# Transformer block with split-precision attention and a top-one routed expert layer

A Trainium2 kernel in raw Bass, and a series of changes to it. Each change is traced through the code, then its result is given.

The kernel normalises eight blocks of 512 tokens, runs sixteen-head attention on operands split into three bf16 parts, and adds the projected result to the residual. While the tensor, vector and scalar engines work through the score units of one block, the gpsimd engine normalises the previous block, computes row slots, and scatters finished rows into `routed`, sorted by expert. After all scatters, forty tiles of 128 rows run through the expert layer in trips of eight: the sync engine loads `rows`, the scalar and tensor engines do the two matmuls and the GELU, and the vector engine combines into two halves of `res`. Every four tiles the gpsimd engine turns `fstats` into scale and shift, the scalar engine writes `final`, and four indirect stores send it to `out`. Counting semaphores alone order the engines.

## The inputs

The reference program's inputs, by name, type and shape:

~~~text
L0_attn_z: float32 [8, 512, 128]
L0_attn_ln_w: float32 [128]
L0_attn_ln_b: float32 [128]
L0_attn_W_qkv: float32 [128, 384]
L0_attn_b_qkv: float32 [384]
L0_attn_W_proj: float32 [128, 128]
L0_attn_b_proj: float32 [128]
L0_ffn_gate_w: float32 [128, 8]
L0_ffn_gate_b: float32 [8]
L0_ffn_w1: float32 [8, 128, 512]
L0_ffn_b1: float32 [8, 512]
L0_ffn_w2: float32 [8, 512, 128]
L0_ffn_b2: float32 [8, 128]
~~~

## The kernel

This version passes the check below. Parts that the changes do not touch are left out, as marked.

~~~python
import concourse.bass as bass
from concourse import mybir
from contextlib import ExitStack
F32 = mybir.dt.float32
BF16 = mybir.dt.bfloat16
I32 = mybir.dt.int32
U32 = mybir.dt.uint32
ALU = mybir.AluOpType
ACT = mybir.ActivationFunctionType
AX = mybir.AxisListType
P = 128
B, S, D = 8, 512, 128
H, DH = 16, 8
E, FF = 8, 512
QB = S // P
TILES = B * QB
GRP = 4
NG = H // GRP
UNITS = B * NG
PARTS = 3
ROWS = PARTS * PARTS * DH
KROWS = 96
HW = 32
EPS = 1e-5
SCALE = DH ** -0.5
ROW = D + 2
CAP = TILES * P + P
STEP = 8
NT = -(-(TILES + E - 1) // STEP) * STEP
GROUP = 4
FC = FF // P
B1 = FF
B2 = B1 + FC
WCOLS = B2 + D
PROJECT_AT = {(1, 1): 0, (1, 2): 1, (1, 3): 2, (2, 1): 3}
RESIDUAL_AT = {(1, 2): 0, (1, 3): 1, (2, 0): 2, (2, 2): 3}
FAR = 1 << 20
IN_RANGE = "the table is made of these values"
ROUND = 1.5 * 2.0 ** 23
def build(nc, z, ln_w, ln_b, w_qk, w_v, b_qk, b_v, w_proj, b_proj, gate_w, gate_b, w1, b1t, w2, b2, out):
    ctx = ExitStack()
    with ctx:
        def sb(name, shape, dt=F32):
            return ctx.enter_context(nc.sbuf_tensor(name, shape, dt))
        def sem(name):
            return ctx.enter_context(nc.semaphore(name))
        q_parts = nc.dram_tensor("q_parts", (B, PARTS * DH, H, S), BF16).ap()
        k_parts = nc.dram_tensor("k_parts", (B, 5 * DH, H, S), BF16).ap()
        routed = nc.dram_tensor("routed", (E * CAP, ROW), F32).ap()
# ... lines 50 to 116 left out
        chosen = spare[:, 0:GROUP * WCOLS].rearrange("p (k c) -> p k c", c=WCOLS)
        rows = spare[:, GROUP * WCOLS:GROUP * WCOLS + STEP * ROW].rearrange("p (k r) -> p k r", r=ROW)
        hidT = rest[:, 0]
        xT = rest[:, 1, 0, 0:2 * P].rearrange("p (k n) -> p k n", n=P)
        yb = rest[:, 1, 1, 0:2 * D].rearrange("p (k d) -> p k d", d=D)
        res = oT[:, 0:2].rearrange("p h (k d) -> p h k d", d=D)
        final = oT[:, 2:4].rearrange("p h (k d) -> p h k d", d=D)
        fstats = sb("fstats", [P, 2, GROUP, 6])
        fmean, fvar, frstd, fshift = (sb(n, [P, GROUP]) for n in ("fmean", "fvar", "frstd", "fshift"))
        out_number = sb("out_number", [P, 2, GROUP], I32)
        ps = ctx.enter_context(nc.psum_tensor("ps", [P, 8, 512], F32))
        MISC = 7
        names = """consts consts2 weights moe_weights ident_ok stat_link stat_ok ve_ok rstd_ok ones_in bv_ok
            bias_ok bias_added
            max_ok max_used nm_link nm_ok mT_ok mrow_ok pair_ok exp_ok vs_ok pv_ok pv_copied
            tr_ok rec_ok norm_ok oT_ok oT_copied proj_ok y_ok ystat_ok mom_link yrstd_ok x1_ok
            x1T_ok x1T_copied logits_ok lg_ok top_ok shifted_ok is_top_ok cand_ok found_ok onehot_ok ex_ok
            total_ok weight_ok ranks_ok ranks_copied place_link token_link token_ok slot_ok pads_ok
            link numbers_ok route_link table_ok routed_out
            later_zn later_twice later_zb later_zT later_znT later_q later_k later_qk_copied later_hi later_rest
            later_mid later_lo later_v
            chosen_ok xT_ok xTc_ok mm1_ok gelu_ok mm2_ok yb_ok res_ok fstat_ok
            fmom_link frstd_ok final_ok""".split()
        sm = {n: sem(n) for n in names}
        pr = {n: [sem(f"{n}{k}") for k in range(2)] for n in
              "zn_ok zT_ok znT_ok q_ok k_ok v_ok hi_ok rest_ok mid_ok lo_ok v_all_ok".split()}
        z_in = [sem(f"z_in{b}") for b in range(B)]
        rows_in = [sem(f"rows_in{k}") for k in range(STEP)]
        loaded = [sem(f"unit_loaded{g}") for g in range(NG)]
        mrow_in = [sem(f"mrow_in{g}") for g in range(NG)]
        parts_out = [sem(f"parts_out{k}") for k in range(2)]
        stored = [sem(f"stored{h}") for h in range(2)]
        LOAD = 16 * 7
        STORE = 16 * 3
        NP = 10
        block = ctx.enter_context(nc.Block())
        def rows_of(ob):
            return y_last if isinstance(ob, int) and ob == B - 1 else y_sb
        def heads(rows_):
            return rows_[:, :].rearrange("p (o n) -> p o n", o=1).to_broadcast([PARTS, GRP, S])
        def moments(eng, st, mean, var, sem_, before):
            sq, dif, dd, both = (mom[:, k, :] for k in range(4))
            eng.tensor_tensor(sq, st[:, :, 2], st[:, :, 5], ALU.add).then_inc(sem_, 1)
            eng.tensor_tensor(dif, st[:, :, 1], st[:, :, 4], ALU.subtract).then_inc(sem_, 1)
            eng.tensor_tensor(both, st[:, :, 1], st[:, :, 4], ALU.add).then_inc(sem_, 1)
            eng.wait_ge(sem_, before + 3)
            eng.tensor_scalar(mean, both, 0.5, None, ALU.mult).then_inc(sem_, 1)
            eng.tensor_tensor(dd, dif, dif, ALU.mult).then_inc(sem_, 1)
            eng.wait_ge(sem_, before + 5)
            eng.tensor_scalar(dd, dd, 0.25, EPS, ALU.mult, ALU.add).then_inc(sem_, 1)
            eng.wait_ge(sem_, before + 6)
            eng.tensor_scalar(sq, sq, 1.0 / D, None, ALU.mult).then_inc(sem_, 1)
            eng.wait_ge(sem_, before + 7)
            eng.tensor_tensor(var, dd, sq, ALU.add).then_inc(sem_, 1)
        MOMENTS = 8
        @block.sync
        def _(sp):
# ... lines 174 to 176 left out
            for b in range(B):
                sp.dma_start(x_sb[:, QB * b:QB * (b + 1), :], zt[:, QB * b:QB * (b + 1), :]).then_inc(z_in[b], 16)
                if b == 1:
                    with nc.allow_non_contiguous_dma(reason="a few columns of parameters"):
                        for dst, src in ((ln_wc[:, :], col(ln_w)), (ln_bc[:, :], col(ln_b)),
# ... lines 182 to 184 left out
                                         (gw_sb[:, :], gate_w), (gb_sb[:, :], row(gate_b))):
                            sp.dma_start(dst, src).then_inc(sm["weights"], 16)
            def store_parts(b, par):
                sp.dma_start(q_parts[bass.ds(b, 1)].rearrange("o (t d) h n -> (o d h) t n", t=PARTS),
                             parts[:, par, 0]).then_inc(parts_out[par], 16)
                kd = k_parts[bass.ds(b, 1)].rearrange("o (t d) h n -> (o d h) t n", t=5)
                sp.dma_start(kd[:, 0:PARTS, :], parts[:, par, 1]).then_inc(parts_out[par], 16)
                sp.dma_start(kd[:, PARTS:5, :], parts[:, par, 1, 0:2]).then_inc(parts_out[par], 16)
            def load(b, g, parts_stored=None):
# ... lines 194 to 219 left out
            def slots(b, first, last, later, stored):
                for g in range(NG):
                    s = NG * b + g
                    if not (last and g > 0):
                        if not (first and g == 0):
                            sp.wait_ge(sm["pair_ok"], 2 * QB * s)
                        if g == 1 and first:
                            load(b + 1, 0, lambda: sp.wait_ge(parts_out[1], STORE))
                        elif g == 1:
                            load(b + 1, 0, lambda: sp.wait_ge(parts_out[0], STORE * (b + 1)))
                        else:
                            load(b + (g + 3) // NG, (g + 3) % NG)
                    if not (last and g == NG - 1):
                        mrow_out(s + 1, (g + 1) % NG)
                    if g == 0 and stored:
                        sp.wait_ge(sm["later_lo"], 2 * b)
                        store_parts(b + 1, 0)
# ... lines 237 to 249 left out
            def first_row(i):
                return nc.values_load(table[0:1, 0, bass.ds(i, 1)], engines=(mybir.EngineType.SP,), min_val=0,
                                      max_val=E * CAP - P, skip_runtime_bounds_check_because=IN_RANGE)
            def load_rows(k, at):
                sp.dma_start(rows[:, k, :], routed[bass.ds(at, P), :]).then_inc(rows_in[k], 16)
            sp.wait_ge(sm["table_ok"], 1)
            sp.wait_ge(sm["routed_out"], 16 * (TILES + E))
            for k in range(STEP):
                load_rows(k, first_row(k))
            with sp.Fori(0, NT // STEP - 1) as r:
                for k in range(STEP):
                    at = first_row(STEP * (r + 1) + k)
                    sp.wait_ge(sm["fstat_ok"], STEP * r + k + 1)
                    load_rows(k, at)
            for h in range(2):
                sp.wait_ge(stored[h], 16 * NT // 2)
        @block.gpsimd
        def _(pool):
            pool.memset(ident[:, :], 0.0).then_inc(sm["ident_ok"], 1)
            pool.memset(ones_b[:, :], 1.0).then_inc(sm["ident_ok"], 1)
            pool.memset(half[:, :], -0.5)
            pool.wait_ge(sm["ident_ok"], 2)
            pool.affine_select(out=ident[:, :], in_=ident[:, :], compare_op=ALU.not_equal, fill=1.0, base=0,
                               pattern=[[-1, P]], channel_multiplier=1).then_inc(sm["ident_ok"], 1)
            pool.affine_select(out=below[:, :], in_=ones_b[:, :], compare_op=ALU.is_gt, fill=0.0, base=0,
# ... lines 275 to 277 left out
            def rstd_of(b):
                r = slice(QB * b, QB * (b + 1))
                pool.wait_ge(sm["stat_ok"], b + 1)
                pool.tensor_scalar(ve[:, r], mv[:, r, 1], EPS, None, ALU.add).then_inc(sm["ve_ok"], 1)
                pool.wait_ge(sm["ve_ok"], b + 1)
                pool.tensor_tensor(rstd[:, r], ve[:, r], half[:, :], ALU.pow).then_inc(sm["rstd_ok"], 1)
            rstd_of(0)
            rstd_of(1)
            for side in range(2):
                for par in range(2):
                    pool.wait_ge(pr["mid_ok"][par], side + 1)
                    pool.tensor_tensor(parts[:, par, side, 2], rest[:, par, side], parts[:, par, side, 1],
                                       ALU.subtract).then_inc(pr["lo_ok"][par], 1)
            pool.memset(token[:, :], 0.0)
            for at, pat, start, ch in ((0, [[CAP, E]], 0, 0), (E, [[-1, E]], E, 0), (2 * E, [[0, 1]], 0, 1),
                                       (2 * E + 1, [[P, NT]], 0, 0), (2 * E + 1 + NT, [[1, NT]], 0, 0)):
                pool.iota(numbers[:, at:at + pat[0][1]], pattern=pat, base=start, channel_multiplier=ch)\
                    .then_inc(sm["consts2"], 1)
            pool.iota(token_i[:, :], pattern=[[P, QB]], base=0, channel_multiplier=1).then_inc(sm["consts2"], 1)
            pool.wait_ge(sm["consts2"], 6)
            pool.tensor_copy(numbers_f[:, :], numbers[:, :]).then_inc(sm["numbers_ok"], 1)
            pool.tensor_copy(token[:, :], token_i[:, :]).then_inc(sm["numbers_ok"], 1)
            pool.memset(pad_row[:, 0:D + 1], 0.0)
            pool.memset(pad_row[:, D + 1:ROW].bitcast(I32), FAR).then_inc(sm["numbers_ok"], 1)
            pool.wait_ge(sm["numbers_ok"], 3)
            pool.tensor_copy(base[:, QB, :], numbers_f[:, 0:E]).then_inc(sm["ranks_copied"], 1)
            pool.tensor_copy(y_sb[:, :, D + 1].bitcast(I32), token[:, :]).then_inc(sm["token_ok"], 1)
            def values(b, g):
                src = v_all[:, QB * b:QB * (b + 1), GRP * DH * g:GRP * DH * (g + 1)]
                pool.tensor_copy(vs[:, g, :, :, 0:DH], src.rearrange("p c (j d) -> p c j d", d=DH))\
                    .then_inc(sm["vs_ok"], 1)
# ... lines 309 to 315 left out
            def later_zn(a):
                if a > 0:
                    pool.wait_ge(sm["later_zT"], a)
                for t in range(QB):
                    n = QB * (a + 2) + t
                    last = pool.tensor_scalar(zn[:, 0, t, :], x_sb[:, n, :], mv[:, n, 0:1], rstd[:, n:n + 1],
                                              ALU.subtract, ALU.mult)
                last.then_inc(sm["later_zn"], 1)
            def twice(a):
                xb = x_sb[:, QB * (a + 2):QB * (a + 3), :]
                pool.wait_ge(sm["later_zn"], a + 1)
                pool.tensor_tensor(xb, xb, xb, ALU.add).then_inc(sm["later_twice"], 1)
                pool.wait_ge(sm["later_twice"], a + 1)
                pool.tensor_tensor(xb, xb, bp_sb[:, :].rearrange("p (o d) -> p o d", o=1)
                                   .to_broadcast([P, QB, D]), ALU.add).then_inc(sm["later_zb"], 1)
            def later_rests(a):
                for side in range(2):
                    pool.wait_ge(sm["later_hi"], 2 * a + side + 1)
                    pool.tensor_tensor(rest[:, 1, side], rest[:, 0, side], parts[:, 0, side, 0],
                                       ALU.subtract).then_inc(sm["later_rest"], 1)
            def later_lows(a):
                for side in range(2):
                    pool.wait_ge(sm["later_mid"], 2 * a + side + 1)
                    pool.tensor_tensor(parts[:, 0, side, 2], rest[:, 1, side], parts[:, 0, side, 1],
                                       ALU.subtract).then_inc(sm["later_lo"], 1)
            def x1_of(ob):
                y = rows_of(ob)
                pool.wait_ge(sm["yrstd_ok"], ob + 1)
                for t in range(QB):
                    last = pool.tensor_scalar(y[:, t, 0:D], y[:, t, 0:D], ymean[:, t:t + 1],
                                              yrstd[:, t:t + 1], ALU.subtract, ALU.mult)
                last.then_inc(sm["x1_ok"], 1)
            def split_maxima(v):
# ... lines 349 to 354 left out
                pool.wait_ge(sm["nm_link"], 3 * v + 1)
                pool.tensor_tensor(negm_r[:, :, :], m, hi, ALU.subtract).then_inc(sm["nm_link"], 1)
                pool.wait_ge(sm["nm_link"], 3 * v + 2)
                pool.tensor_copy(mid, negm_r[:, :, :]).then_inc(sm["nm_link"], 1)
                pool.wait_ge(sm["nm_link"], 3 * v + 3)
                pool.tensor_tensor(lo, negm_r[:, :, :], mid, ALU.subtract).then_inc(sm["nm_ok"], 1)
            def norm_of(ob):
                pool.wait_ge(sm["ystat_ok"], QB * (ob + 1))
                moments(pool, ystats, ymean[:, :], yvar[:, :], sm["mom_link"], MOMENTS * ob)
                pool.wait_ge(sm["mom_link"], MOMENTS * (ob + 1))
                pool.tensor_tensor(yrstd[:, :], yvar[:, :], half[:, :], ALU.pow).then_inc(sm["yrstd_ok"], 1)
            def route(ob):
                PL = QB + 7
                def link(op, n):
                    op.then_inc(sm["place_link"], 1)
                    pool.wait_ge(sm["place_link"], PL * ob + n)
                pool.wait_ge(sm["ranks_copied"], ob + 2)
                link(pool.tensor_copy(base[:, 0, :], base[:, QB, :]), 1)
                for t in range(QB):
                    link(pool.tensor_tensor(base[:, t + 1, :], base[:, t, :], ranks[:, 1, t, :], ALU.add), t + 2)
                link(pool.tensor_tensor(place[:, :, :], base[:, 0:QB, :], ranks[:, 0, :, :], ALU.add), QB + 2)
                link(pool.tensor_tensor(place[:, :, :], place[:, :, :], onehot[:, :, :], ALU.mult), QB + 3)
                for n, w in ((4, 4), (5, 2), (6, 1)):
                    link(pool.tensor_tensor(place[:, :, 0:w], place[:, :, 0:w], place[:, :, w:2 * w], ALU.add),
                         QB + n)
                link(pool.tensor_copy(slot[:, ob % 2, :], place[:, :, 0]), QB + 7)
                pool.wait_ge(sm["weight_ok"], ob + 1)
                pool.wait_ge(sm["x1_ok"], ob + 1)
                for t in range(QB):
                    pool.indirect_dma_start(routed[:, :], bass.IndirectOffsetOnAxis(ap=slot[:, ob % 2, t:t + 1], axis=0),
                                            rows_of(ob)[:, t, :], None).then_inc(sm["routed_out"], 16)
            def next_numbers(nb):
                pool.tensor_scalar(token[:, :], token[:, :], float(S), None, ALU.add)\
                    .then_inc(sm["token_link"], 1)
                if nb < B - 1:
                    pool.wait_ge(sm["routed_out"], 16 * QB * nb)
                pool.wait_ge(sm["token_link"], nb)
                pool.tensor_copy(rows_of(nb)[:, :, D + 1].bitcast(I32), token[:, :]).then_inc(sm["token_ok"], 1)
            def slots(b, first, last, later):
                for g in range(NG):
                    if not (last and g == NG - 1):
                        split_maxima(NG * b + g + 1)
                    if not (first and g == 0) and not (last and g > 0):
                        pool.wait_ge(sm["pv_ok"], QB * (NG * b + g))
                        values(b if g == 0 else b + 1, (g - 1) % NG)
                    if g == 0 and b > 1:
                        route(b - 2)
                        next_numbers(b - 1)
                    if g == 1 and later:
                        later_zn(b)
                    if g == 2:
                        if not first:
                            norm_of(b - 1)
                            x1_of(b - 1)
                        if later:
                            twice(b)
                    if g == 3 and later:
                        later_rests(b)
                        later_lows(b)
            split_maxima(0)
            for b in range(B):
                slots(b, b == 0, b == B - 1, b < B - 2)
            next_numbers(B - 1)
            route(B - 2)
            norm_of(B - 1)
            x1_of(B - 1)
            route(B - 1)
            pool.tensor_scalar(pad_slot[:, :], base[:, QB, :], numbers_f[:, 2 * E:2 * E + 1], None, ALU.add)\
                .then_inc(sm["pads_ok"], 1)
            pool.wait_ge(sm["pads_ok"], 1)
            for e in range(E):
                pool.indirect_dma_start(routed[:, :], bass.IndirectOffsetOnAxis(ap=pad_slot[:, e:e + 1], axis=0),
                                        pad_row[:, :], None).then_inc(sm["routed_out"], 16)
            def store(n):
                h = n % 2
                pool.wait_ge(sm["fstat_ok"], GROUP * (n + 1))
                moments(pool, fstats[:, h], fmean[:, :], fvar[:, :], sm["fmom_link"], (MOMENTS + 2) * n)
                pool.wait_ge(sm["fmom_link"], (MOMENTS + 2) * n + MOMENTS)
                pool.tensor_tensor(frstd[:, :], fvar[:, :], half[:, :], ALU.pow).then_inc(sm["fmom_link"], 1)
                pool.wait_ge(sm["fmom_link"], (MOMENTS + 2) * n + MOMENTS + 1)
                pool.tensor_tensor(fshift[:, :], fmean[:, :], frstd[:, :], ALU.mult).then_inc(sm["fmom_link"], 1)
                pool.wait_ge(sm["fmom_link"], (MOMENTS + 2) * (n + 1))
                pool.tensor_scalar(fshift[:, :], fshift[:, :], -1.0, None, ALU.mult).then_inc(sm["frstd_ok"], 1)
                pool.wait_ge(sm["final_ok"], n + 1)
                for k in range(GROUP):
                    pool.indirect_dma_start(
                        out[:, :], bass.IndirectOffsetOnAxis(ap=out_number[:, h, k:k + 1].bitcast(U32), axis=0),
                        final[:, h, k, :], None, bounds_check=TILES * P - 1, oob_is_err=False)\
                        .then_inc(stored[h], 16)
            for n in range(NT // GROUP):
                store(n)
        @block.vector
        def _(dve):
            V = nc.vector
            def z_stats(b):
                dve.wait_ge(z_in[b], 16)
                for t in range(QB):
                    V.bn_stats(zstats[:, QB * b + t, :], x_sb[:, QB * b + t, :]).then_inc(sm["stat_link"], 1)
                dve.wait_ge(sm["stat_link"], QB * b + QB)
                for t in range(QB):
                    last = V.bn_aggr(mv[:, QB * b + t, :], zstats[:, QB * b + t, :])
                last.then_inc(sm["stat_ok"], 1)
            def zn_of(b, k):
                for t in range(QB):
                    last = V.tensor_scalar(zn[:, k, t, :], x_sb[:, bass.ds(QB * b + t, 1), :]
                                           .rearrange("p o d -> p (o d)"), mv[:, bass.ds(QB * b + t, 1), 0],
                                           rstd[:, bass.ds(QB * b + t, 1)], ALU.subtract, ALU.mult)
                return last
            z_stats(0)
            z_stats(1)
            V.memset(zero_rows[:, :], 0.0).then_inc(sm["consts"], 1)
            V.memset(one_rows[:, :], 1.0).then_inc(sm["consts"], 1)
            for b in range(2):
                dve.wait_ge(sm["rstd_ok"], b + 1)
                zn_of(b, b).then_inc(pr["zn_ok"][b], 1)
            for t in (qs, ks):
                V.memset(t[64:KROWS, :, :, :].rearrange("p g j n -> p (g j n)").bitcast(U32), 0)\
                 .then_inc(sm["consts"], 1)
            dve.wait_ge(sm["weights"], 16 * NP)
            V.tensor_copy(bv_rep[:, :], bv_col[:, :].to_broadcast([P, P])).then_inc(sm["bv_ok"], 1)
            for side, name in ((0, "q_ok"), (1, "k_ok")):
                for par in range(2):
                    dve.wait_ge(pr[name][par], 1)
                    dve.wait_ge(pr["hi_ok"][par], side + 1)
                    V.scalar_tensor_tensor(
                        out=rest[:, par, side], in0=ps[:, 2 + 2 * side + par, :], scalar=b_qkc[:, side:side + 1],
                        in1=parts[:, par, side, 0], op0=ALU.add, op1=ALU.subtract).then_inc(pr["rest_ok"][par], 1)
            V.memset(vs[:, :, :, :, :], 0.0).then_inc(sm["link"], 1)
            dve.wait_ge(sm["link"], 1)
            V.memset(vs[:, :, :, :, DH:DH + 1], 1.0).then_inc(sm["consts"], 1)
            dve.wait_ge(sm["bias_ok"], 1)
            V.tensor_tensor(bp_sb[:, :], ps[:, 0, 0:D], bp_sb[:, :], ALU.add).then_inc(sm["bias_added"], 1)
            dve.wait_ge(sm["bias_added"], 1)
            for b in range(2):
                xb = x_sb[:, QB * b:QB * (b + 1), :]
                V.scalar_tensor_tensor(out=xb, in0=xb, scalar=2.0, in1=bp_sb[:, :]
                                       .rearrange("p (o d) -> p o d", o=1).to_broadcast([P, QB, D]),
                                       op0=ALU.mult, op1=ALU.add)
            z_stats(2)
            def maximum(v, par, j, qb):
                n = GRP * QB * v + QB * j + qb
                if j == 0 and qb == 0 and not (isinstance(v, int) and v < 2):
                    dve.wait_ge(sm["nm_ok"], v - 1)
                dve.wait_ge(sm["max_ok"], n + 1)
                V.tensor_reduce(negm[:, par, qb, j:j + 1], ps[:, 4 + qb % 2, :], AX.X, ALU.max, negate=True)\
                 .then_inc(sm["max_used"], 1)
            by_head = ps[:, MISC, :].rearrange("p (h c) -> p h c", c=HW)
            def row_sums(ob, qb):
                dve.wait_ge(sm["tr_ok"], QB * ob + qb + 1)
                if qb > 0:
                    dve.wait_ge(sm["norm_ok"], QB * ob + qb)
                V.reciprocal(rec[:, :], by_head[:, :, DH]).then_inc(sm["rec_ok"], 1)
            def normalise(ob, qb):
                o = by_head
                dve.wait_ge(sm["rec_ok"], QB * ob + qb + 1)
                V.tensor_tensor(o_sb[:, qb, :].rearrange("p (h d) -> p h d", d=DH), o[:, :, 0:DH],
                                rec[:, :].rearrange("p (h o) -> p h o", o=1).to_broadcast([P, H, DH]),
                                ALU.mult).then_inc(sm["norm_ok"], 1)
            def residual(ob, qb, y):
                t = QB * ob + qb
                dve.wait_ge(sm["proj_ok"], t + 1)
                V.tensor_tensor(y[:, qb, 0:D], ps[:, MISC, P:2 * P], x_sb[:, bass.ds(t, 1), :]
                                .rearrange("p o d -> p (o d)"), ALU.add).then_inc(sm["y_ok"], 1)
            def y_stats(ob, qb, y):
                dve.wait_ge(sm["y_ok"], QB * ob + qb + 1)
                V.bn_stats(ystats[:, qb, :], y[:, qb, 0:D]).then_inc(sm["ystat_ok"], 1)
            def over_tiles(a):
                return a.rearrange("p (o e) -> p o e", o=1).to_broadcast([P, QB, E])
            def over_experts(a):
                return a[:, :].rearrange("p (t o) -> p t o", o=1).to_broadcast([P, QB, E])
            rev = numbers_f[:, E:2 * E]
            def gate(ob, step):
                n = ob + 1
                if step == 0:
                    dve.wait_ge(sm["logits_ok"], n)
                    V.tensor_tensor(logits[:, :, :], ps[:, MISC, 0:QB * E].rearrange("p (t e) -> p t e", e=E),
                                    over_tiles(gb_sb[:, :]), ALU.add).then_inc(sm["lg_ok"], 1)
                if step == 1:
                    dve.wait_ge(sm["lg_ok"], n)
# ... lines 534 to 559 left out
            def slots(b, first, last, later):
                for g in range(NG):
                    s = NG * b + g
                    more = not (last and g >= 2)
                    for kc in range(QB):
                        for qb in range(QB):
                            if more:
                                maximum(s + 2, g % 2, kc, qb)
                            if first:
                                continue
                            if qb == 0 and (g, kc) in RESIDUAL_AT:
                                y_stats(b - 1, RESIDUAL_AT[g, kc], y_sb)
                            if g == 0 and kc > 0:
                                if qb == 2:
                                    if kc == 1:
                                        dve.wait_ge(sm["max_used"], GRP * QB * (s + 2) + QB * kc + qb + 1)
                                    row_sums(b - 1, kc - 1)
                                if qb == 3:
                                    normalise(b - 1, kc - 1)
                            if (g, kc, qb) == (1, 0, 0):
                                row_sums(b - 1, QB - 1)
                            if (g, kc, qb) == (1, 0, 1):
                                normalise(b - 1, QB - 1)
                            if g == 3 and kc >= 2:
                                gate(b - 1, QB * (kc - 2) + qb)
                        if not first and (g, kc) in PROJECT_AT:
                            if PROJECT_AT[g, kc] == 0:
                                dve.wait_ge(sm["token_ok"], b)
                                dve.wait_ge(sm["later_zb"], b if not last else b - 1)
                            residual(b - 1, PROJECT_AT[g, kc], y_sb)
                    if not first and g == 3:
                        weight(b - 1, y_sb)
# ... lines 592 to 614 left out
            def link(op):
                links[0] += 1
                op.then_inc(sm["route_link"], 1)
                dve.wait_ge(sm["route_link"], links[0])
# ... lines 619 to 648 left out
            def choose(i, k):
                e = nc.values_load(table[0:1, 1, bass.ds(i, 1)], engines=(mybir.EngineType.DVE,), min_val=0,
                                   max_val=E - 1, skip_runtime_bounds_check_because=IN_RANGE)
                if not (isinstance(i, int) and i < GROUP):
                    dve.wait_ge(sm["gelu_ok"], i - GROUP + 1)
                    dve.wait_ge(sm["yb_ok"], i - GROUP + 1)
                V.tensor_copy(chosen[:, k % GROUP, :], w1_sb[:, bass.ds(e * WCOLS, WCOLS)])\
                 .then_inc(sm["chosen_ok"], 1)
            def add_bias(i, k, r):
                dve.wait_ge(rows_in[k], 16 * (r + 1))
                dve.wait_ge(sm["mm2_ok"], i + 1)
                V.tensor_tensor(yb[:, k % 2, :], ps[:, 4 + k % 2, 0:D], chosen[:, k % GROUP, B2:WCOLS], ALU.add)\
                 .then_inc(sm["yb_ok"], 1)
            def combine(i, k, r):
                h, c = k // GROUP, k % GROUP
                if c == 0 and not (isinstance(r, int) and r == 0):
                    dve.wait_ge(stored[h], 16 * GROUP * r)
                dve.wait_ge(sm["yb_ok"], i + 1)
                V.scalar_tensor_tensor(out=res[:, h, c, :], in0=yb[:, k % 2, :], scalar=rows[:, k, D:D + 1],
                                       in1=rows[:, k, 0:D], op0=ALU.mult, op1=ALU.add).then_inc(sm["res_ok"], 1)
                V.tensor_copy(out_number[:, h, c:c + 1], rows[:, k, D + 1:ROW].bitcast(I32))
                dve.wait_ge(sm["res_ok"], i + 1)
                V.bn_stats(fstats[:, h, c, :], res[:, h, c, :]).then_inc(sm["fstat_ok"], 1)
            def steps(r, first, last):
                for k in range(STEP):
                    i = STEP * r + k
                    before = (i - 1, (k - 1) % STEP, r if k > 0 else r - 1)
                    if not (first and k == 0):
                        add_bias(*before)
                    if not (last and k >= STEP - 2):
                        choose(i + 2, (k + 2) % STEP)
                    if not (first and k == 0):
                        combine(*before)
# ... lines 682 to 690 left out
        def _(act):
            A = nc.scalar
            act.wait_ge(sm["weights"], 16 * NP)
            for par in range(2):
                act.wait_ge(pr["zT_ok"][par], 1)
                A.activation(znT[:, par, :], ps[:, par, :], ACT.Identity, bias=ln_bc[:, 0:1],
                             scale=ln_wc[:, 0:1]).then_inc(pr["znT_ok"][par], 1)
            for side, name in ((0, "q_ok"), (1, "k_ok")):
                for par in range(2):
                    act.wait_ge(pr[name][par], 1)
                    A.activation(parts[:, par, side, 0], ps[:, 2 + 2 * side + par, :], ACT.Identity,
                                 bias=b_qkc[:, side:side + 1]).then_inc(pr["hi_ok"][par], 1)
                for par in range(2):
                    act.wait_ge(pr["rest_ok"][par], side + 1)
                    A.activation(parts[:, par, side, 1], rest[:, par, side], ACT.Copy)\
                     .then_inc(pr["mid_ok"][par], 1)
            for par in range(2):
                act.wait_ge(pr["v_ok"][par], 1)
                A.activation(v_all[:, QB * par:QB * (par + 1), :].rearrange("p c d -> p (c d)"),
                             ps[:, 6 + par, :], ACT.Copy).then_inc(pr["v_all_ok"][par], 1)
            def exps(s, kc, jp):
                n = 2 * QB * s + 2 * kc + jp
# ... lines 713 to 723 left out
            def copy_mrow(v):
                act.wait_ge(sm["mT_ok"], v + 1)
                A.activation(mrow[:, :], ps[0:PARTS * GRP, MISC, :], ACT.Copy).then_inc(sm["mrow_ok"], 1)
            def copy_oT(ob, qb):
                act.wait_ge(sm["oT_ok"], QB * ob + qb + 1)
                A.activation(oT_sb[:, :], ps[:, MISC, 0:P], ACT.Copy).then_inc(sm["oT_copied"], 1)
            def copy_x1T(ob):
                act.wait_ge(sm["x1T_ok"], ob + 1)
                A.activation(x1T[:, :], ps[:, MISC, :], ACT.Copy).then_inc(sm["x1T_copied"], 1)
            def gate_exp(ob):
                act.wait_ge(sm["shifted_ok"], ob + 1)
                A.activation(ex[:, :, :], shifted[:, :, :], ACT.Exp).then_inc(sm["ex_ok"], 1)
            def later_znT(a):
                act.wait_ge(sm["later_zT"], a + 1)
                A.activation(znT[:, 0, :], ps[:, MISC, :], ACT.Identity, bias=ln_bc[:, 0:1],
                             scale=ln_wc[:, 0:1]).then_inc(sm["later_znT"], 1)
# ... lines 740 to 758 left out
            def slots(b, first, last, later):
                for g in range(NG):
                    s = NG * b + g
                    for kc in range(QB):
                        if kc == 1 and not (last and g == NG - 1):
                            act.wait_ge(mrow_in[g], 48 * (b + 1))
                            copy_mrow(s + 1)
                        exps(s, kc, 0)
                        exps(s, kc, 1)
                        if kc == 0 and not (first and g == 0):
                            copy_pv(s - 1, (g - 1) % NG, None if first else b)
                        if not first:
                            if (g, kc) in PROJECT_AT:
                                copy_oT(b - 1, PROJECT_AT[g, kc])
                            if (g, kc) == (3, 1):
                                copy_x1T(b - 1)
                            if (g, kc) == (3, 3):
                                gate_exp(b - 1)
                        if later:
                            if (g, kc) == (2, 2):
                                later_znT(b)
                            if (g, kc) == (2, 3):
                                later_copy(b, 0, first)
                            if (g, kc) == (3, 0):
                                later_copy(b, 1, first)
                            if (g, kc) == (3, 1):
                                later_his(b)
                            if (g, kc) == (3, 2):
                                later_values(b)
                            if (g, kc) == (3, 3):
                                later_mids(b)
# ... lines 790 to 800 left out
            def copy_xT(i, k):
                act.wait_ge(sm["xT_ok"], i + 1)
                if not (isinstance(i, int) and i < 2):
                    act.wait_ge(sm["mm1_ok"], i - 1)
                A.activation(xT[:, k % 2, :], ps[:, 0, 0:P], ACT.Copy).then_inc(sm["xTc_ok"], 1)
            def gelu(i, k):
                act.wait_ge(sm["mm1_ok"], i + 1)
                if not (isinstance(i, int) and i < 2):
                    act.wait_ge(sm["mm2_ok"], i - 1)
                for c in range(FC):
                    last = A.activation(hidT[:, k % 2, P * c:P * (c + 1)], ps[:, 1 + k % 2, P * c:P * (c + 1)],
                                        ACT.Gelu, bias=chosen[:, k % GROUP, B1 + c:B1 + c + 1])
                last.then_inc(sm["gelu_ok"], 1)
            def finish(n, h):
                act.wait_ge(sm["frstd_ok"], n + 1)
                for k in range(GROUP):
                    last = A.activation(final[:, h, k, :], res[:, h, k, :], ACT.Identity,
                                        scale=frstd[:, k:k + 1], bias=fshift[:, k:k + 1])
                last.then_inc(sm["final_ok"], 1)
            def steps(r, first, last):
                for k in range(STEP):
                    i = STEP * r + k
                    if not (last and k >= STEP - 2):
                        copy_xT(i + 2, (k + 2) % STEP)
                    if not (last and k == STEP - 1):
                        gelu(i + 1, (k + 1) % STEP)
                    if k % GROUP == GROUP - 1 and not (first and k < GROUP):
                        n = (STEP // GROUP) * r + k // GROUP - 1
                        finish(n, (k // GROUP - 1) % 2)
            copy_xT(0, 0)
            copy_xT(1, 1)
            gelu(0, 0)
            steps(0, True, False)
            with act.Fori(1, NT // STEP - 1) as r:
                steps(r, False, False)
            steps(NT // STEP - 1, False, True)
            finish(NT // GROUP - 1, 1)
        @block.tensor
        def _(pe):
            T = nc.tensor
            pe.wait_ge(sm["ident_ok"], 5)
            for par in range(2):
                pe.wait_ge(pr["zn_ok"][par], 1)
                for t in range(QB):
                    last = T.transpose(ps[:, par, P * t:P * (t + 1)], zn[:, par, t, :], ident[:, :])
                last.then_inc(pr["zT_ok"][par], 1)
            pe.wait_ge(sm["weights"], 16 * NP)
            for side, name in ((0, "q_ok"), (1, "k_ok")):
                for par in range(2):
                    pe.wait_ge(pr["znT_ok"][par], 1)
                    T.matmul(ps[:, 2 + 2 * side + par, :], wqk_sb[:, D * side:D * (side + 1)],
                             znT[:, par, :], start=True, stop=True).then_inc(pr[name][par], 1)
            for par in range(2):
                for t in range(QB):
                    last = T.matmul(ps[:, 6 + par, P * t:P * (t + 1)], znT[:, par, P * t:P * (t + 1)],
                                    wv_sb[:, :], start=True, stop=True)
                last.then_inc(pr["v_ok"][par], 1)
            pe.wait_ge(sm["bv_ok"], 1)
            T.matmul(ps[:, 0, 0:D], bv_rep[:, :], wp_sb[:, :], start=True, stop=True).then_inc(sm["bias_ok"], 1)
            for par in range(2):
                pe.wait_ge(pr["rest_ok"][par], 2)
                pe.wait_ge(pr["hi_ok"][par], 2)
                pe.wait_ge(pr["v_all_ok"][par], 1)
            pe.wait_ge(sm["bias_added"], 1)
            pe.wait_ge(sm["consts"], 5)
            pe.wait_ge(sm["ones_in"], 16 * NG)
            def maximum_scores(v, g, j, qb):
# ... lines 868 to 1012 left out
            def slots(b, first, last, later):
                for g in range(NG):
                    s = NG * b + g
                    pe.wait_ge(mrow_in[g], 48 * (b + 1))
                    more = not (last and g >= 2)
                    if more:
                        pe.wait_ge(loaded[(g + 2) % NG], LOAD * (b + (g + 2) // NG + 1))
                    def ahead(kc, qb):
                        if more:
                            maximum_scores(s + 2, (g + 2) % NG, kc, qb)
                    for kc in range(QB):
                        ahead(kc, 0)
                        scores(s, g, kc, 0)
                        scores(s, g, kc, 1)
                        ahead(kc, 1)
                        scores(s, g, kc, 2)
                        scores(s, g, kc, 3)
                        ahead(kc, 2)
                        before_pv(b, g, kc, first, last, later)
                        if kc > 0:
                            pv(s, g, kc - 1)
                        elif not (first and g == 0):
                            pv(s - 1, (g - 1) % NG, QB - 1)
                        ahead(kc, 3)
                        after_pv(b, g, kc, first, last, later)
# ... lines 1038 to 1062 left out
            def expert_of(i):
                return nc.values_load(table[0:1, 1, bass.ds(i, 1)], engines=(mybir.EngineType.PE,), min_val=0,
                                      max_val=E - 1, skip_runtime_bounds_check_because=IN_RANGE)
# ... lines 1066 to 1088 left out
            def steps(r, last):
                for k in range(STEP):
                    i = STEP * r + k
                    e = expert_of(i)
                    if not (last and k >= STEP - 2):
                        transpose_rows(i + 2, (k + 2) % STEP, r + (k + 2) // STEP)
                    if not (last and k == STEP - 1):
                        up(i + 1, (k + 1) % STEP)
                    down(i, k, e)
# ... lines 1098 to 1104 left out
_INS = ["z", "ln_w", "ln_b", "w_qk", "w_v", "b_qk", "b_v", "w_proj", "b_proj", "gate_w", "gate_b",
        "w1", "b1t", "w2", "b2"]
def kernel(**inputs):
# ... lines 1108 to 1110 left out
    def given(name):
        return np.asarray(inputs[name])
# ... lines 1113 to 1126 left out
    args = [nc.dram_tensor(n, arrays[n].shape, mybir.dt.from_np(arrays[n].dtype), kind="ExternalInput").ap()
            for n in _INS]
    out = nc.dram_tensor("out", (B * S, D), F32, kind="ExternalOutput").ap()
# ... lines 1130 to 1133 left out
~~~

## The check

Each version is built for the chip and then run in the instruction-level simulator with its race detector on. The run must end, and the outputs must be finite and agree with the reference within bounds. A version can fail by a data race (a PSUM bank conflict among them), a semaphore race, a deadlock, NaN or inf, wrong values, a read of memory that it has not written, or a refusal by the build. The simulator fills memory that was never written with NaN and refuses most reads of bytes that still belong to an earlier tile.

## Change 1, to the kernel above

~~~diff
--- before.py
+++ after.py
@@ -435,8 +435,8 @@
                 pool.tensor_tensor(fshift[:, :], fmean[:, :], frstd[:, :], ALU.mult).then_inc(sm["fmom_link"], 1)
                 pool.wait_ge(sm["fmom_link"], (MOMENTS + 2) * (n + 1))
                 pool.tensor_scalar(fshift[:, :], fshift[:, :], -1.0, None, ALU.mult).then_inc(sm["frstd_ok"], 1)
-                pool.wait_ge(sm["final_ok"], n + 1)
                 for k in range(GROUP):
+                    pool.wait_ge(sm["final_ok"], GROUP * n + k + 1)
                     pool.indirect_dma_start(
                         out[:, :], bass.IndirectOffsetOnAxis(ap=out_number[:, h, k:k + 1].bitcast(U32), axis=0),
                         final[:, h, k, :], None, bounds_check=TILES * P - 1, oob_is_err=False)\
@@ -454,34 +454,36 @@
                 for t in range(QB):
                     last = V.bn_aggr(mv[:, QB * b + t, :], zstats[:, QB * b + t, :])
                 last.then_inc(sm["stat_ok"], 1)
-            def zn_of(b, k):
-                for t in range(QB):
-                    last = V.tensor_scalar(zn[:, k, t, :], x_sb[:, bass.ds(QB * b + t, 1), :]
-                                           .rearrange("p o d -> p (o d)"), mv[:, bass.ds(QB * b + t, 1), 0],
-                                           rstd[:, bass.ds(QB * b + t, 1)], ALU.subtract, ALU.mult)
+            def zn_of(b):
+                for t in range(QB):
+                    n = QB * b + t
+                    last = V.tensor_scalar(zn[:, b, t, :], x_sb[:, n, :], mv[:, n, 0:1], rstd[:, n:n + 1],
+                                           ALU.subtract, ALU.mult)
                 return last
+            V.memset(zero_rows[:, :], 0.0).then_inc(sm["consts"], 1)
+            V.memset(one_rows[:, :], 1.0).then_inc(sm["consts"], 1)
+            for t in (qs, ks):
+                V.memset(t[64:KROWS, 0, :, :].rearrange("p j n -> p (j n)").bitcast(U32), 0)\
+                 .then_inc(sm["consts"], 1)
             z_stats(0)
             z_stats(1)
-            V.memset(zero_rows[:, :], 0.0).then_inc(sm["consts"], 1)
-            V.memset(one_rows[:, :], 1.0).then_inc(sm["consts"], 1)
             for b in range(2):
                 dve.wait_ge(sm["rstd_ok"], b + 1)
-                zn_of(b, b).then_inc(pr["zn_ok"][b], 1)
-            for t in (qs, ks):
-                V.memset(t[64:KROWS, :, :, :].rearrange("p g j n -> p (g j n)").bitcast(U32), 0)\
-                 .then_inc(sm["consts"], 1)
-            dve.wait_ge(sm["weights"], 16 * NP)
+                zn_of(b).then_inc(pr["zn_ok"][b], 1)
+            dve.wait_ge(sm["weights"], 16 * 6)
             V.tensor_copy(bv_rep[:, :], bv_col[:, :].to_broadcast([P, P])).then_inc(sm["bv_ok"], 1)
-            for side, name in ((0, "q_ok"), (1, "k_ok")):
-                for par in range(2):
+            for par in range(2):
+                for side, name in ((0, "q_ok"), (1, "k_ok")):
                     dve.wait_ge(pr[name][par], 1)
                     dve.wait_ge(pr["hi_ok"][par], side + 1)
                     V.scalar_tensor_tensor(
                         out=rest[:, par, side], in0=ps[:, 2 + 2 * side + par, :], scalar=b_qkc[:, side:side + 1],
                         in1=parts[:, par, side, 0], op0=ALU.add, op1=ALU.subtract).then_inc(pr["rest_ok"][par], 1)
-            V.memset(vs[:, :, :, :, :], 0.0).then_inc(sm["link"], 1)
-            dve.wait_ge(sm["link"], 1)
-            V.memset(vs[:, :, :, :, DH:DH + 1], 1.0).then_inc(sm["consts"], 1)
+                if par == 0:
+                    for side in range(2):
+                        dve.wait_ge(pr["mid_ok"][par], side + 1)
+                        V.tensor_tensor(parts[:, par, side, 2], rest[:, par, side], parts[:, par, side, 1],
+                                        ALU.subtract).then_inc(pr["lo_ok"][par], 1)
             dve.wait_ge(sm["bias_ok"], 1)
             V.tensor_tensor(bp_sb[:, :], ps[:, 0, 0:D], bp_sb[:, :], ALU.add).then_inc(sm["bias_added"], 1)
             dve.wait_ge(sm["bias_added"], 1)
@@ -490,7 +492,8 @@
                 V.scalar_tensor_tensor(out=xb, in0=xb, scalar=2.0, in1=bp_sb[:, :]
                                        .rearrange("p (o d) -> p o d", o=1).to_broadcast([P, QB, D]),
                                        op0=ALU.mult, op1=ALU.add)
-            z_stats(2)
+            for b in range(2, B):
+                z_stats(b)
             def maximum(v, par, j, qb):
                 n = GRP * QB * v + QB * j + qb
                 if j == 0 and qb == 0 and not (isinstance(v, int) and v < 2):
~~~

The change rearranges the vector engine's prologue (its memsets, statistics, weights wait and low parts) and makes `store` wait on `final_ok` once per tile instead of once per group. Two things are to be checked: whether `consts` reaches the 5 that the tensor engine waits for, with everything it stands for written, and whether the increments of `final_ok` in `finish` match the counts awaited in `store`.

`consts` gets one count each from the memsets of `zero_rows`, `one_rows`, `qs` and `ks`, the last two now clearing group 0 only. The memset of `vs[:, :, :, :, DH:DH + 1]` that gave the fifth is deleted, so four of the five remain for `pe.wait_ge(sm["consts"], 5)`. `finish` adds 1 to `final_ok` per group, while `store(0)` awaits 2 at `k` = 1; that needs `finish(1)`, whose `frstd_ok` comes from `store(1)`, behind `store(0)`. Both places are broken.

An earlier line is met first. The tensor engine passes `bv_ok` before it tests `consts`, and the vector engine raises `bv_ok` only behind its new `dve.wait_ge(sm["weights"], 16 * 6)`; `store` follows all routing. `NP = 10` parameter loads each add 16 to `weights`, issued with no wait between them. The Trainium skill's DMA page says completion is not FIFO per issuing engine, so 96 can come from any six loads, or from shares of all ten. The copy from `bv_col` behind the wait has no definite set of loads before it: a semaphore race, and a hazard on the chip too.

Verdict: it fails with a semaphore race.

Result: the version failed with a semaphore race.

~~~text
SemaphoreRace: DVE (I-2021) waits for semaphore $102 weights >= 96, which can be met by SP (I-54) (incremented it to 16), SP (I-55) (incremented it to 32), SP (I-56) (incremented it to 48), SP (I-57) (incremented it to 64), SP (I-58) (incremented it to 80), SP (I-59) (incremented it to 96) and also by SP (I-58) (incremented it to 80), SP (I-59) (incremented it to 96), SP (I-60) (incremented it to 112), SP (I-61) (incremented it to 128), SP (I-62) (incremented it to 144), SP (I-63) (incremented it to 160): on hardware the wait may pass after either.
~~~

## Change 2, to the kernel above

~~~diff
--- before.py
+++ after.py
@@ -136,7 +136,7 @@
             later_zn later_twice later_zb later_zT later_znT later_q later_k later_qk_copied later_hi later_rest
             later_mid later_lo later_v
             chosen_ok xT_ok xTc_ok mm1_ok gelu_ok mm2_ok yb_ok res_ok fstat_ok
-            fmom_link frstd_ok final_ok""".split()
+            fmom_link frstd_ok final_ok stored""".split()
         sm = {n: sem(n) for n in names}
         pr = {n: [sem(f"{n}{k}") for k in range(2)] for n in
               "zn_ok zT_ok znT_ok q_ok k_ok v_ok hi_ok rest_ok mid_ok lo_ok v_all_ok".split()}
@@ -145,7 +145,6 @@
         loaded = [sem(f"unit_loaded{g}") for g in range(NG)]
         mrow_in = [sem(f"mrow_in{g}") for g in range(NG)]
         parts_out = [sem(f"parts_out{k}") for k in range(2)]
-        stored = [sem(f"stored{h}") for h in range(2)]
         LOAD = 16 * 7
         STORE = 16 * 3
         NP = 10
@@ -261,8 +260,7 @@
                     at = first_row(STEP * (r + 1) + k)
                     sp.wait_ge(sm["fstat_ok"], STEP * r + k + 1)
                     load_rows(k, at)
-            for h in range(2):
-                sp.wait_ge(stored[h], 16 * NT // 2)
+            sp.wait_ge(sm["stored"], 16 * NT)
         @block.gpsimd
         def _(pool):
             pool.memset(ident[:, :], 0.0).then_inc(sm["ident_ok"], 1)
@@ -440,7 +438,7 @@
                     pool.indirect_dma_start(
                         out[:, :], bass.IndirectOffsetOnAxis(ap=out_number[:, h, k:k + 1].bitcast(U32), axis=0),
                         final[:, h, k, :], None, bounds_check=TILES * P - 1, oob_is_err=False)\
-                        .then_inc(stored[h], 16)
+                        .then_inc(sm["stored"], 16)
             for n in range(NT // GROUP):
                 store(n)
         @block.vector
@@ -662,7 +660,8 @@
             def combine(i, k, r):
                 h, c = k // GROUP, k % GROUP
                 if c == 0 and not (isinstance(r, int) and r == 0):
-                    dve.wait_ge(stored[h], 16 * GROUP * r)
+                    n = (STEP // GROUP) * r + h
+                    dve.wait_ge(sm["stored"], 16 * GROUP * (n - 1))
                 dve.wait_ge(sm["yb_ok"], i + 1)
                 V.scalar_tensor_tensor(out=res[:, h, c, :], in0=yb[:, k % 2, :], scalar=rows[:, k, D:D + 1],
                                        in1=rows[:, k, 0:D], op0=ALU.mult, op1=ALU.add).then_inc(sm["res_ok"], 1)
~~~

The change replaces the two semaphores `stored[h]` by one, `sm["stored"]`, which all output stores increment, and rewrites the waits in `combine` and at the end of the sync engine. Two things are to be checked: whether the count awaited in `combine` can be reached only once every store of group `n - 2` has completed, and whether `16 * NT` covers every output store.

Group `n` awaits `16 * GROUP * (n - 1)`, the sum of groups 0 to `n - 2` at 64 each. This proves them complete only if no store of group `n - 1` can add before they have all completed. In the last trip `combine` of tile 36 opens group 9 and awaits 512. `store(8)` needs `fstat_ok` at 36, given by `combine` of tile 35, and `final_ok` at 9. The scalar engine runs `finish(8)` at tile 39, where `last` skips `gelu`; the preceding `gelu(39)` takes its bias from `choose(39)`, which the vector engine issues before `combine` of tile 36.

So group 8's stores can be in flight during that wait and add to the same count as group 7's. The Trainium skill's DMA page warns of exactly this: a later transfer's early engine completions fill the count. At 512 a store of group 7 can be incomplete while `out_number[:, 1, 0:1]` is rewritten. The wait is a semaphore race.

The closing `16 * NT` is 640, forty stores of 16, so it covers every store; the first place fails.

Verdict: it fails with a semaphore race.

Result: the version failed with a semaphore race.

~~~text
SemaphoreRace: Pool (I-1911) increments semaphore 185:stored from 512 to 528 and is not ordered after DVE (I-3584)'s wait for it >= 512, which can be met by Pool (I-1879) (incremented it to 464), Pool (I-1882) (incremented it to 480), Pool (I-1885) (incremented it to 496), Pool (I-1888) (incremented it to 512) and also by Pool (I-1882) (incremented it to 480), Pool (I-1885) (incremented it to 496), Pool (I-1888) (incremented it to 512) and this update: on hardware the wait may pass after either.
~~~

## Change 3, to the kernel above

~~~diff
--- before.py
+++ after.py
@@ -123,6 +123,7 @@
         final = oT[:, 2:4].rearrange("p h (k d) -> p h k d", d=D)
         fstats = sb("fstats", [P, 2, GROUP, 6])
         fmean, fvar, frstd, fshift = (sb(n, [P, GROUP]) for n in ("fmean", "fvar", "frstd", "fshift"))
+        res_number = sb("res_number", [P, GROUP], I32)
         out_number = sb("out_number", [P, 2, GROUP], I32)
         ps = ctx.enter_context(nc.psum_tensor("ps", [P, 8, 512], F32))
         MISC = 7
@@ -135,7 +136,7 @@
             link numbers_ok route_link table_ok routed_out
             later_zn later_twice later_zb later_zT later_znT later_q later_k later_qk_copied later_hi later_rest
             later_mid later_lo later_v
-            chosen_ok xT_ok xTc_ok mm1_ok gelu_ok mm2_ok yb_ok res_ok fstat_ok
+            chosen_ok xT_ok xTc_ok mm1_ok gelu_ok mm2_ok yb_ok res_ok number_ok fstat_ok
             fmom_link frstd_ok final_ok""".split()
         sm = {n: sem(n) for n in names}
         pr = {n: [sem(f"{n}{k}") for k in range(2)] for n in
@@ -661,12 +662,15 @@
                  .then_inc(sm["yb_ok"], 1)
             def combine(i, k, r):
                 h, c = k // GROUP, k % GROUP
-                if c == 0 and not (isinstance(r, int) and r == 0):
-                    dve.wait_ge(stored[h], 16 * GROUP * r)
                 dve.wait_ge(sm["yb_ok"], i + 1)
                 V.scalar_tensor_tensor(out=res[:, h, c, :], in0=yb[:, k % 2, :], scalar=rows[:, k, D:D + 1],
                                        in1=rows[:, k, 0:D], op0=ALU.mult, op1=ALU.add).then_inc(sm["res_ok"], 1)
-                V.tensor_copy(out_number[:, h, c:c + 1], rows[:, k, D + 1:ROW].bitcast(I32))
+                V.tensor_copy(res_number[:, c:c + 1], rows[:, k, D + 1:ROW].bitcast(I32)).then_inc(sm["number_ok"], 1)
+                if c == GROUP - 1:
+                    if not (isinstance(r, int) and r == 0):
+                        dve.wait_ge(stored[h], 16 * GROUP * r)
+                    dve.wait_ge(sm["number_ok"], i + 1)
+                    V.tensor_copy(out_number[:, h, :], res_number[:, :])
                 dve.wait_ge(sm["res_ok"], i + 1)
                 V.bn_stats(fstats[:, h, c, :], res[:, h, c, :]).then_inc(sm["fstat_ok"], 1)
             def steps(r, first, last):
@@ -824,7 +828,7 @@
                         copy_xT(i + 2, (k + 2) % STEP)
                     if not (last and k == STEP - 1):
                         gelu(i + 1, (k + 1) % STEP)
-                    if k % GROUP == GROUP - 1 and not (first and k < GROUP):
+                    if k % GROUP == GROUP - 2 and not (first and k < GROUP):
                         n = (STEP // GROUP) * r + k // GROUP - 1
                         finish(n, (k // GROUP - 1) % 2)
             copy_xT(0, 0)
~~~

The change collects row numbers in `res_number`, copies them to `out_number` at each group's last tile, moves the `stored[h]` wait there, and calls `finish` one step earlier. Two things are to be checked: whether `res[:, h]` and `fstats[:, h]` are written again only after `finish` and `moments` have read them, and whether `out_number[:, h, :]` is rewritten only after the stores using it complete.

Tile `4n` opens group `n` and writes `res[:, h, 0]`, last read by `finish(n - 2)`. With `GROUP - 2` the scalar engine runs `finish(n - 2)` at step `4n - 2`, ahead of `gelu(4n)` at step `4n - 1`. `add_bias` of tile `4n` awaits `mm2_ok` at `4n + 1`; that second matmul consumes the `hidT` half which `gelu(4n)` fills, and `gelu` waits for `mm2_ok` before reusing a half. The Trainium skill's PSUM page calls the ScalarE queue strict FIFO, so the reads of `finish(n - 2)` come first. `finish(n - 2)` itself awaits `frstd_ok` at `n - 1`, raised after `moments` has read `fstats[:, h]`. Both buffers are free.

At `c == GROUP - 1` the vector engine awaits `stored[h]` at `64r`, four stores of 16 for each of the `r` earlier groups of that half. `store(n)` cannot add yet, since its `fstat_ok` at `4n + 4` is given afterwards. `number_ok` at `i + 1` covers the four copies into `res_number`, and only then is `out_number[:, h, :]` rewritten. `finish(n)` needs that same `fstat_ok`, so `final[:, h]` is protected too. No circle forms: `store(n)` needs scalar work up to `finish(n - 1)` at step `4n + 2`, ahead of `finish(n)` at step `4n + 6`.

Verdict: it passes the check.

Result: the version passed the check.

## Change 4, to the kernel above

~~~diff
--- before.py
+++ after.py
@@ -135,7 +135,7 @@
             link numbers_ok route_link table_ok routed_out
             later_zn later_twice later_zb later_zT later_znT later_q later_k later_qk_copied later_hi later_rest
             later_mid later_lo later_v
-            chosen_ok xT_ok xTc_ok mm1_ok gelu_ok mm2_ok yb_ok res_ok fstat_ok
+            chosen_ok xT_ok xTc_ok mm1_ok gelu_ok mm2_ok yb_ok res_ok number_ok fstat_ok
             fmom_link frstd_ok final_ok""".split()
         sm = {n: sem(n) for n in names}
         pr = {n: [sem(f"{n}{k}") for k in range(2)] for n in
@@ -824,7 +824,7 @@
                         copy_xT(i + 2, (k + 2) % STEP)
                     if not (last and k == STEP - 1):
                         gelu(i + 1, (k + 1) % STEP)
-                    if k % GROUP == GROUP - 1 and not (first and k < GROUP):
+                    if k % GROUP == GROUP - 2 and not (first and k < GROUP):
                         n = (STEP // GROUP) * r + k // GROUP - 1
                         finish(n, (k // GROUP - 1) % 2)
             copy_xT(0, 0)
~~~

The change calls `finish` on the scalar engine at the third tile of each group instead of the fourth, and declares a semaphore `number_ok`. Two things are to be checked: whether the earlier wait on `frstd_ok` depends only on work that does not need later scalar instructions, and whether each group is still finished exactly once, in order, with the right half of `res` and `final`.

`finish(n)` now stands at step `4n + 6`, behind `gelu(4n + 7)`. Its wait for `frstd_ok` at `n + 1` is met by `store(n)`, which needs `fstat_ok` at `4n + 4`, given by `combine` of tile `4n + 3`. That tile's `add_bias` awaits `mm2_ok` at `4n + 4`, a product of `gelu(4n + 3)`, four tiles earlier on the scalar engine. `choose(4n + 6)`, just before that `combine`, awaits `gelu_ok` at `4n + 3`. `store(n - 1)`, ahead of `store(n)`, needs `finish(n - 1)` from step `4n + 2`; the wait on `stored[h]` at tile `4n` needs `finish(n - 2)`. Every link lies earlier, so no circle forms.

Trip 0 skips `k` = 2 and runs `finish(0, 0)` at `k` = 6. Trips 1 to 4 run `2r - 1` with half 1 at `k` = 2 and `2r` with half 0 at `k` = 6, which gives 1 to 8; the closing call is `finish(9, 1)`. Half equals `n % 2`, as in `store`. `combine` still awaits `stored[h]` before reusing a half, so `res` and `final` stay protected. `number_ok` gains no wait or increment.

Verdict: it passes the check.

Result: the version passed the check.
